# A change to a kernel

A Trainium2 kernel in raw Bass. Each change is traced through the code before it is run; then its result is given, and at the end why.

## The reference

~~~python
import numpy as np
import jax
import jax.numpy as jnp
def _softmax(x, axis=-1):
    return jax.nn.softmax(x, axis=axis)
def _gelu(x):
    return jax.nn.gelu(x, approximate=True)
def _silu(x):
    return jax.nn.silu(x)
def _sigmoid(x):
    return jax.nn.sigmoid(x)
def _layernorm(x, axis=-1, eps=1e-05):
    m = jnp.mean(x, axis=axis, keepdims=True)
    v = jnp.var(x, axis=axis, keepdims=True)
    return (x - m) / jnp.sqrt(v + eps)
def _scatter_add(tgt, idx, src, axis=0):
    return tgt.at[idx].add(src)
def _segment_sum(src, seg, n):
    return jax.ops.segment_sum(src, seg, n)
kernel_name = 'mk_adj_preln_d1_adj_r2_a7ce50'
def setup_inputs(seed: int=0):
    np.random.seed(seed)
    _w = jnp.asarray
    def _rec_inputs():
        import jax
        import jax.numpy as jnp
        _gk = jax.random.key(seed)
        x = -0.0005207 + 1.001 * jax.random.normal(jax.random.fold_in(_gk, 1), (8192, 128), jnp.float32)
        _w = (1.0 + jnp.arange(8192, dtype=jnp.float32)) ** (-0.5)
        _w = _w / _w.mean()
        _pij = jnp.clip(0.000488281 * _w[:, None] * _w[None, :], 0.0, 1.0)
        _a = jax.random.uniform(jax.random.fold_in(_gk, 2), (8192, 8192)) < _pij
        _a = jnp.logical_or(_a, jnp.eye(8192, dtype=bool))
        _af = _a.astype(jnp.float32)
        _af = _af * jax.random.uniform(jax.random.fold_in(_gk, 3), (8192, 8192), jnp.float32, 0.05, 1)
        adj = _af
        return (x, adj)
    x, adj = _rec_inputs()
    def _L0_gnn_setup():
        import jax, jax.numpy as jnp
        import numpy as np
        N = 4096
        D_IN = 128
        D_OUT = 128
        key = jax.random.key(seed)
        k1, k2, k3 = jax.random.split(key, 3)
        x = jax.random.normal(k1, (N, D_IN), dtype=jnp.float32)
        adj = jax.random.uniform(k2, (N, N), dtype=jnp.float32)
        W = jax.random.normal(k3, (D_OUT, D_IN), dtype=jnp.float32) * (1.0 / np.sqrt(D_IN))
        return {'x': x, 'adj': adj, 'W': W}
    _L0_gnn_all = _L0_gnn_setup()
    _L0_gnn_in = {k: v for k, v in _L0_gnn_all.items() if k in ('W',)}
    del _L0_gnn_all
    return {'x': x, 'adj': adj, 'L0_gnn_W': _L0_gnn_in['W']}
def reference(x, adj, L0_gnn_W):
    import jax
    import jax.numpy as jnp
    def _L0_gnn_ref(x, adj, W):
        import jax, jax.numpy as jnp
        import numpy as np
        N = 4096
        D_IN = 128
        D_OUT = 128
        A_hat = adj + jnp.eye(adj.shape[0], dtype=adj.dtype)
        d_inv_sqrt = jnp.sum(A_hat, axis=1) ** (-0.5)
        A_norm = d_inv_sqrt[:, None] * A_hat * d_inv_sqrt[None, :]
        support = x @ W.T
        out = A_norm @ support
        return jax.nn.relu(out)
    h = jnp.maximum(_layernorm(x, axis=-1), 0.0)
    x = x + _L0_gnn_ref(h, adj, L0_gnn_W)
    return x
_drawn_inputs = setup_inputs
def setup_inputs(seed=0):
    import zlib
    import numpy as np
    out = dict(_drawn_inputs(seed))
    spreads = {}
    factors = {}
    for name, (base, spread) in spreads.items():
        noise = np.random.default_rng([zlib.crc32(name.encode()), seed]).standard_normal(out[name].shape)
        drawn = base * np.exp(spread * noise) if base else spread * noise
        out[name] = jnp.asarray(drawn.astype(out[name].dtype))
    for name, factor in factors.items():
        out[name] = (out[name] * factor).astype(out[name].dtype)
    return out
~~~

## The kernel

This version passes the check below. Lines that stand in the diff are not repeated here, as marked.

~~~python
import concourse.bass as bass
from concourse import mybir
from contextlib import ExitStack
F32 = mybir.dt.float32
ALU = mybir.AluOpType
ACT = mybir.ActivationFunctionType
AXX = mybir.AxisListType.X
P = 128
# ... lines 9 to 24 stand in the diff
        self.block, self.summed = kind != "far", kind != "again"
        self.chunk = 0
class Plan:
    def __init__(self, G):
        self.G = G
        last_kept = [min(g + BANDS[g], G - 1) for g in range(G)]
        near_left = [list(range(last_kept[g] + 1)) for g in range(G)]
        again_left = [list(range(last_kept[g] + 1, G)) for g in range(G)]
        self.far_chunks = []
        far_left = []
        for g in range(G):
            wide = (G - 1 - last_kept[g])
            cuts = [c * wide // (-(-wide // SUB)) for c in range(-(-wide // SUB) + 1)] if wide else [0]
            self.far_chunks.append(len(cuts) - 1)
            row = []
            for a in range(SUB):
                for k in range(len(cuts) - 1):
                    r = Load("far", g, last_kept[g] + 1 + cuts[k], a, (cuts[k + 1] - cuts[k]) * B)
                    r.chunk = k
                    row.append(r)
            far_left.append(row)
        far_unsummed = [len(row) for row in far_left]
        unsummed = [0] * G
        rows_left = [G] * G
        self.loads, self.blocks, self.sessions, self.slots, self.parked_rows = [], [], [], [], []
        events, later = [], []
        ready = [None] * G
        begun = [False] * G
        slot_busy = [None] * SLOTS
        slot_free_at = [0.0] * SLOTS
        flight, to_add, to_sum, waiting, units = [], [], [], [], []
        act_jobs, dve_jobs, pe_jobs, pool_jobs = [], [], [], []
        holder = {}
# ... lines 58 to 69 stand in the diff
            later.append((at, n, what))
        def summed(n, at):
            i = self.loads[n].strip
            unsummed[i] -= 1
            if not (unsummed[i] or near_left[i]):
                pe_jobs.append((at + US_LAG, US_MIX, "mix", i))
        def end_session(i, at):
            s = holder.pop(i)
            if not rows_left[i]:
                s["how"] = "gather"
                dve_jobs.append((at, 0.7, "gather", s["no"]))
            elif i in parked:
                s["how"] = "merge"
                dve_jobs.append((at, 0.7, "merge", s["no"]))
            else:
                s["how"] = "park"
                parked.add(i)
                self.parked_rows.append(i)
                act_jobs.append((at, 0.6, "park", s["no"]))
        def may(what, arg):
            if what == "gather":
                return total_free <= t
            if what == "project":
                return aux_free <= t
            if what == "mix":
# ... lines 95 to 101 stand in the diff
                    return jobs.pop(k)
            return None
        while len(self.blocks) < G * G or dve_jobs or act_jobs or pe_jobs or pool_jobs or holder:
            t += step
            assert t < 3000
            for x in [x for x in later if x[0] <= t]:
                later.remove(x)
                k = self.slots[x[1]]
                slot_busy[k].discard(x[2])
                if not slot_busy[k]:
                    slot_busy[k] = None
                    slot_free_at[k] = t
            for x in [x for x in flight if x[0] <= t]:
                flight.remove(x)
                n = x[1]
                r = self.loads[n]
                if r.kind == "first":
                    to_add.append(n)
                if r.kind == "far":
                    to_sum.append(n)
                elif r.strip != r.column:
                    waiting.append((n, t + 0.1))
            if len(hidden_at) < min(g + 1, G) and (not hidden_at or hidden_at[-1] and hidden_at[-1] <= t):
                put(t, "x", len(hidden_at))
                dve_jobs.append((t + 8, 2.4, "normalise", len(hidden_at)))
                hidden_at.append(None)
# ... lines 128 to 135 stand in the diff
                if run in choice:
# ... lines 137 to 157 stand in the diff
                    self.slots.append(slot)
                    put(t, "fetch", n)
                    dma = max(dma, t - step) + US_MB * r.columns / (4 * B if r.kind == "far" else B)
                    slot_busy[slot] = {k for k, on in (("multiply", r.block), ("sum", r.summed)) if on}
                    self.loads.append(r)
                    if r.kind == "first":
                        unsummed[r.strip] += 1
                    flight.append((dma + US_LAND, n))
            if pool <= t:
                job = pick(pool_jobs)
                if job:
                    _, took, what, arg = job
                    put(t, what, arg)
                    pool = max(pool, t - step) + took
                    if what == "eye":
                        waiting.append((arg, pool + 0.1))
                    elif what == "scale":
                        act_jobs.append((pool + US_LAG, US_HIDDEN, "hidden", arg))
            if dve <= t:
                job = pick(dve_jobs)
                if job:
                    _, took, what, arg = job
                    put(t, what, arg)
                    dve = max(dve, t - step) + took
# ... lines 182 to 189 stand in the diff
                        normal_at[arg] = dve + 1.5
                    elif what == "merge" or what == "gather":
                        s = self.sessions[arg]
                        bank_free.append((dve, s["bank"], s))
                        if what == "gather":
                            total_free = float("inf")
                            gathered.append((dve, s["row"]))
                            pe_jobs.append((dve + 0.8, 1.6, "project", s["row"]))
                elif to_add:
                    n = to_add.pop(0)
                    r = self.loads[n]
                    put(t, "reduce", n)
                    start = max(dve, t - step)
                    dve = start + US_FIRST + (US_ADD if begun[r.strip] else 0.0)
                    begun[r.strip] = True
                    release(n, "sum", start + 1.3)
                    summed(n, dve)
                    if r.strip == r.column:
                        pool_jobs.append((start + 1.4, US_EYE, "eye", n))
            if act <= t:
                job = pick(act_jobs)
                if job:
                    _, took, what, arg = job
                    put(t, what, arg)
                    act = max(act, t - step) + took
                    if what == "park":
                        s = self.sessions[arg]
# ... lines 217 to 223 stand in the diff
                    n = to_sum.pop(0)
                    r = self.loads[n]
                    put(t, "sum", n)
                    act = max(act, t - step) + 0.3 + r.columns / 1200
                    release(n, "sum", act)
                    far_unsummed[r.strip] -= 1
                    if not far_unsummed[r.strip]:
                        dve_jobs.append((act + US_LAG, 0.5, "far", r.strip))
            units += [x for x in waiting if ready[self.loads[x[0]].column] is not None
                      and max(ready[self.loads[x[0]].column], x[1]) <= t]
            waiting = [x for x in waiting if x not in units]
            if pe <= t:
                job = pick(pe_jobs)
                open_bank = [b for b in bank_free if b[0] <= t]
                able = [x for x in units if self.loads[x[0]].strip in holder] if not open_bank else units
                if job:
                    _, took, what, arg = job
                    put(t, what, arg)
# ... lines 242 to 250 stand in the diff
                elif able:
                    x = able[0]
                    units.remove(x)
                    n = x[0]
                    i = self.loads[n].strip
                    if i not in holder:
                        open_bank.sort(key=lambda b: b[0])
                        bank_free.remove(open_bank[0])
                        s = dict(no=len(self.sessions), row=i, bank=open_bank[0][1], former=open_bank[0][2],
                                 begin=len(self.blocks))
                        self.sessions.append(s)
                        holder[i] = s
                    s = holder[i]
                    s["end"] = len(self.blocks)
                    put(t, "block", len(self.blocks))
                    self.blocks.append((n, s))
                    pe = max(pe, t - step) + US_BLOCK
                    release(n, "multiply", pe)
                    rows_left[i] -= 1
                    if not rows_left[i]:
                        end_session(i, pe + 0.2)
            for i in list(holder):
                idle = not any(self.loads[x[0]].strip == i for x in units)
                soon = any(self.loads[x[0]].strip == i and ready[self.loads[x[0]].column] is not None for x in waiting)
                soon = soon or any(self.loads[n].strip == i and self.loads[n].block
                                   and ready[self.loads[n].column] is not None for _, n in flight)
                if len(holder) == NACC and idle and not soon and i < G - 1 and not any(b[0] <= t + 4 for b in bank_free):
                    end_session(i, max(t, pe) + 0.2)
        self.x_after = [0, 0] + [k + 1 for k, (_, row) in enumerate(gathered) if row in parked]
        assert len(self.x_after) >= G
        for k, (_, row) in enumerate(gathered):
            after = self.x_after[k]
            put(gathered[after - 1][0] if after else max(ready), "again_x", row)
        self.timeline = [what for _, _, what in sorted(events)]
        self.us = t
def gcn_kernel(nc, x, adj, adj_t, wT, out):
    G = x.shape[0]
    D = P
    EPS = 1e-5
    plan = Plan(G)
    loads, blocks, timeline = plan.loads, plan.blocks, plan.timeline
    adj_rows = adj.rearrange("(g a p) e -> g a p e", a=SUB, p=P)
    ctx = ExitStack()
    with ctx:
        def sb(name, shape, dt=F32):
            return ctx.enter_context(nc.sbuf_tensor(name, shape, dt))
        def pb(name):
            return ctx.enter_context(nc.psum_tensor(name, [P, B], F32))
        def sem(name):
            return ctx.enter_context(nc.semaphore(name))
        parks = [e[1] for e in timeline if e[0] == "park"]
        merges = [e[1] for e in timeline if e[0] == "merge"]
        gathers = [e[1] for e in timeline if e[0] == "gather"]
        row_of = [s["row"] for s in plan.sessions]
        parked_rows = plan.parked_rows
# ... lines 306 to 312 stand in the diff
        factor = sb("factor", [P, G, SUB])
        minus_half = sb("minus_half", [P, SUB])
        ones = sb("ones", [P, 1])
# ... lines 316 to 322 stand in the diff
        minus_mean = sb("minus_mean", [P, SUB])
        rstd = sb("rstd", [P, SUB])
# ... lines 325 to 331 stand in the diff
        aux = pb("aux")
        landed = [sem(f"landed{k}") for k in range(SLOTS)]
        w_in = sem("w_in")
# ... lines 335 to 340 stand in the diff
        multiplied = sem("multiplied")
        far_summed = sem("far_summed")
        halved = sem("halved")
        folded = sem("folded")
        row_added = sem("row_added")
        far_reduced = sem("far_reduced")
        far_total_ready = sem("far_total_ready")
        mixed = sem("mixed")
        degree_ready = sem("degree_ready")
        factor_ready = sem("factor_ready")
        scale_ready = sem("scale_ready")
        parked_ready = sem("parked_ready")
        merged_ready = sem("merged_ready")
        stats_ready = sem("stats_ready")
        moments_ready = sem("moments_ready")
        var_ready = sem("var_ready")
        rstd_ready = sem("rstd_ready")
# ... lines 358 to 363 stand in the diff
        slots = plan.slots
        uses, former = [], []
        for n, k in enumerate(slots):
            uses.append(slots[:n].count(k))
            former.append(max((m for m in range(n) if slots[m] == k), default=None))
        far_no, half_no, block_no, eye_no = {}, {}, {}, {}
        row_adds = [0] * G
        added = 0
        for e in timeline:
            if e[0] == "sum":
                far_no[e[1]] = len(far_no) + 1
            elif e[0] == "reduce":
                half_no[e[1]] = len(half_no) + 1
                added += 1
                row_adds[loads[e[1]].strip] = added
            elif e[0] == "eye":
                eye_no[e[1]] = len(eye_no) + 1
            elif e[0] == "block":
                block_no[blocks[e[1]][0]] = e[1] + 1
        def there(eng, n):
            eng.wait_ge(landed[slots[n]], 16 * (uses[n] + 1))
        def slot_free(eng, n):
            m = former[n]
            if m in far_no:
                eng.wait_ge(far_summed, far_no[m])
            if m in half_no:
                eng.wait_ge(halved, half_no[m])
            if m in block_no:
                eng.wait_ge(multiplied, block_no[m])
        def row_sums(g):
            return S[:, g].rearrange("p t d -> p (t d)")
        def parked_there(eng, k):
            row = row_of[k]
            eng.wait_ge(parked_ready, parked_rows.index(row) + 1)
            earlier = [m for m in merges if row_of[m] == row and m < k]
            if earlier:
                eng.wait_ge(merged_ready, merges.index(earlier[-1]) + 1)
        block = ctx.enter_context(nc.Block())
        @block.sync
        def _(sp):
            for e in timeline:
                if e[0] == "fetch":
                    n = e[1]
                    r = loads[n]
                    if former[n] is not None:
                        slot_free(sp, n)
                    to = slot[slots[n]][:].rearrange("p t i -> p (t i)")
                    if r.block:
                        sp.dma_start(to, adj_t[r.strip, r.column]).then_inc(landed[slots[n]], 16)
                    else:
# ... lines 414 to 419 stand in the diff
            nc.gpsimd.memset(ident[:], 0.0).then_inc(consts_ready, 1)
            nc.gpsimd.memset(minus_half[:], -0.5).then_inc(consts_ready, 1)
            nc.gpsimd.memset(ones[:], 1.0).then_inc(consts_ready, 1)
            pool.wait_ge(consts_ready, 3)
            nc.gpsimd.affine_select(out=ident[:], in_=ident[:], compare_op=ALU.not_equal, fill=1.0, base=0,
                                    pattern=[[-1, P]], channel_multiplier=1).then_inc(ident_ready, 1)
            pool.wait_ge(ident_ready, 1)
            again = stores = 0
            for e in timeline:
                if e[0] == "eye":
                    n = e[1]
                    pool.wait_ge(halved, half_no[n])
                    for t in range(SUB):
                        own = slot[slots[n]][:, t, t * P:(t + 1) * P]
                        last = nc.gpsimd.tensor_tensor(out=own, in0=own, in1=ident[:], op=ALU.add)
# ... lines 435 to 452 stand in the diff
                    pool.wait_ge(var_ready, g + 1)
                    if g >= 1:
                        pool.wait_ge(scale_ready, g)
                    nc.gpsimd.tensor_tensor(out=rstd[:], in0=variance[:], in1=minus_half[:],
                                            op=ALU.pow).then_inc(rstd_ready, 1)
                    pool.wait_ge(rstd_ready, g + 1)
                    nc.gpsimd.tensor_tensor(out=shift[:], in0=minus_mean[:], in1=rstd[:],
                                            op=ALU.mult).then_inc(shift_ready, 1)
                elif e[0] == "scale":
                    g = e[1]
                    pool.wait_ge(degree_ready, g + 1)
                    nc.gpsimd.tensor_tensor(out=factor[:, g, :], in0=degree[:], in1=minus_half[:],
                                            op=ALU.pow).then_inc(factor_ready, 1)
# ... lines 466 to 476 stand in the diff
            for e in timeline:
                if e[0] == "sum":
                    n = e[1]
                    r = loads[n]
                    there(act, n)
                    if r.strip >= 2:
                        act.wait_ge(far_total_ready, r.strip - 1)
                    piece = slot[slots[n]][:].rearrange("p t i -> p (t i)")[:, 0:r.columns]
                    nc.scalar.activation(piece, piece, ACT.Copy,
                                         accum_out=far_sums[:, r.strip % 2, r.part, r.chunk:r.chunk + 1]).then_inc(
                        far_summed, 1)
                elif e[0] == "park":
                    s = plan.sessions[e[1]]
                    act.wait_ge(multiplied, s["end"] + 1)
                    nc.scalar.copy(parked[:, parked_rows.index(s["row"]), :],
                                   acc[s["bank"]][:]).then_inc(parked_ready, 1)
                elif e[0] == "hidden":
# ... lines 494 to 539 stand in the diff
                    dve.wait_ge(x_in, 16 * (g + 1))
                    for s in range(SUB):
                        last = nc.vector.bn_stats(stats[:, s, :], xg[:, s, :])
                    last.then_inc(stats_ready, 1)
                    dve.wait_ge(stats_ready, g + 1)
                    for s in range(SUB):
                        last = nc.vector.bn_aggr(moments[:, s, :], stats[:, s, :])
                    last.then_inc(moments_ready, 1)
                    dve.wait_ge(moments_ready, g + 1)
                    if g >= 1:
                        dve.wait_ge(shift_ready, g)
                    nc.vector.tensor_scalar(minus_mean[:], moments[:, :, 0], -1.0, None, ALU.mult)
                    nc.vector.tensor_scalar(variance[:], moments[:, :, 1], EPS, None, ALU.add).then_inc(var_ready, 1)
                elif e[0] == "far":
                    g = e[1]
                    chunks = plan.far_chunks[g]
                    if g >= 2:
                        dve.wait_ge(degree_ready, g - 1)
                    if chunks:
                        dve.wait_ge(far_summed, max(far_no[n] for n in far_no if loads[n].strip == g))
                        nc.vector.tensor_reduce(far_total[:, g % 2], far_sums[:, g % 2, :, 0:chunks], AXX,
                                                ALU.add).then_inc(far_reduced, 1)
                        far_folds += 1
                        dve.wait_ge(far_reduced, far_folds)
                        nc.vector.tensor_scalar(far_total[:, g % 2], far_total[:, g % 2], 1.0, None,
                                                ALU.add).then_inc(far_total_ready, 1)
                    else:
                        nc.vector.memset(far_total[:, g % 2], 1.0).then_inc(far_total_ready, 1)
                elif e[0] == "degree":
                    g = e[1]
                    dve.wait_ge(mixed, g + 1)
                    dve.wait_ge(far_total_ready, g + 1)
                    if g >= 1:
                        dve.wait_ge(factor_ready, g)
# ... lines 574 to 583 stand in the diff
                    dve.wait_ge(multiplied, s["end"] + 1)
                    parked_there(dve, e[1])
                    home = parked[:, parked_rows.index(s["row"]), :]
                    nc.vector.tensor_tensor(out=home, in0=acc[s["bank"]][:], in1=home,
                                            op=ALU.add).then_inc(merged_ready, 1)
# ... lines 589 to 603 stand in the diff
            fins = 0
            for e in timeline:
                if e[0] == "block":
                    k = e[1]
                    n, s = blocks[k]
                    r = loads[n]
                    if k == s["begin"] and s["former"]:
                        former_session = s["former"]
                        if former_session["how"] == "park":
                            pe.wait_ge(parked_ready, parks.index(former_session["no"]) + 1)
                        elif former_session["how"] == "merge":
# ... lines 615 to 625 stand in the diff
                elif e[0] == "mix":
                    g = e[1]
                    pe.wait_ge(row_added, row_adds[g])
                    if g == 0:
                        pe.wait_ge(consts_ready, 3)
                    else:
                        pe.wait_ge(degree_ready, g)
                    for a in range(SUB):
                        last = nc.tensor.matmul(aux[:, a:a + 1], row_sums(g)[:, a * P:(a + 1) * P], ones[:],
# ... lines 635 to 650 stand in the diff
    import concourse.bacc as bacc
    from concourse.bass_utils import run_bass_kernel_spmd
    nc = bacc.Bacc("TRN2", target_bir_lowering=False, num_devices=1, dynamic_dma_scratch_size=1024)
    G = x.shape[0] // B
    arrays = {"x": np.ascontiguousarray(x.reshape(G, SUB, P, P).transpose(0, 2, 1, 3)),
              "adj": np.ascontiguousarray(adj),
              "adj_t": np.ascontiguousarray(adj.reshape(G, B, G, SUB, P).transpose(0, 2, 4, 3, 1)).reshape(
                  G, G, P, SUB * B),
              "w": np.ascontiguousarray(L0_gnn_W.T)}
    aps = [nc.dram_tensor(n, a.shape, mybir.dt.from_np(a.dtype), kind="ExternalInput").ap() for n, a in arrays.items()]
    out = nc.dram_tensor("out", arrays["x"].shape, F32, kind="ExternalOutput").ap()
    gcn_kernel(nc, *aps, out)
    result = run_bass_kernel_spmd(nc, [arrays], core_ids=[0]).results[0]["out"]
    return result.transpose(0, 2, 1, 3).reshape(x.shape)
~~~

## The check

Each version is built for the chip and then run in the instruction-level simulator with its race detector on. The run must end, and the outputs must be finite and agree with the reference within bounds. A version can fail by a data race, a semaphore race, a deadlock, NaN or inf, wrong values, a read of memory that it has not written, or a refusal by the build. The simulator fills memory that was never written with NaN and refuses most reads of bytes that still belong to an earlier tile.

## Change 1, to the kernel above

~~~diff
--- before.py
+++ after.py
@@ -9,16 +9,17 @@
 SUB = 4
 B = P * SUB
 BANDS = (3,) * 16
-SLOTS = 18
+SLOTS = 19
 NACC = 7
 BACKLOG = (5,) * 16
 KEEP_FREE = 1
 LEAST = (2,) * 17
-US_MB = 2.8
-US_LAND = 2.2
+FAR_LAST = (0,) * 16
+SOON = 1
+US_START, US_MB, US_LAND = 0.7, 2.52, 2.3
 US_BLOCK = 3.45
-US_FIRST, US_ADD, US_LAG = 2.1, 0.7, 0.2
-US_MIX, US_DEGREE, US_SCALE, US_HIDDEN, US_EYE = 1.0, 0.4, 1.7, 2.1, 2.1
+US_FIRST, US_ADD, US_LAG = 2.05, 0.75, 0.15
+US_MIX, US_DEGREE, US_SCALE, US_HIDDEN, US_EYE = 1.0, 0.3, 1.6, 1.8, 3.8
 class Load:
     def __init__(self, kind, strip, column, part, columns):
         self.kind, self.strip, self.column, self.part, self.columns = kind, strip, column, part, columns
@@ -58,12 +59,13 @@
         bank_free = [(0.0, b, None) for b in range(NACC)]
         parked = set()
         hidden_at, normal_at, gathered = [], {}, []
-        t, step = 8.0, 0.1
+        t, step = US_START, 0.1
         dma = t
         act = dve = pe = pool = 0.0
         g, run = 0, None
         total_free = aux_free = 0.0
         dve_jobs += [(t, 0.4, "far", h) for h in range(G) if not far_left[h] and h < 2]
+        mixed_at, far_at, degrees = {}, {}, 0
         def put(at, *what):
             events.append((at, len(events), what))
         def release(n, what, at):
@@ -95,7 +97,11 @@
                 return aux_free <= t
             if what == "scale":
                 return normal_at.get(arg, 1e9) <= t
+            if what == "far":
+                return degrees >= arg - 1
             return True
+        def known(b):
+            return ready[b] is not None or SOON and not near_left[b] and not far_left[b]
         def pick(jobs):
             for k, job in enumerate(jobs):
                 if job[0] <= t and may(job[2], job[3]):
@@ -128,8 +134,8 @@
             if dma <= t and None in slot_busy:
                 while g < G and not (near_left[g] or far_left[g]):
                     g += 1
-                ahead = len(units) + sum(ready[self.loads[x[0]].column] is not None for x in waiting) + sum(
-                    self.loads[n].block and ready[self.loads[n].column] is not None for _, n in flight)
+                ahead = len(units) + sum(known(self.loads[x[0]].column) for x in waiting) + sum(
+                    self.loads[n].block and known(self.loads[n].column) for _, n in flight)
                 r = None
                 choice = [("first", h) for h in range(g, G if g >= G - 1 else G - 1)]
                 choice += [("again", i) for i in range(min(g + 1, G))]
@@ -137,21 +143,22 @@
                     choice = [run] + choice
                 for k, (kind, i) in enumerate(choice):
                     left = again_left[i] if kind == "again" else near_left[i]
-                    known = [b for b in left if ready[b] is not None]
-                    if known and ((kind, i) == run or len(known) >= min(len(left), LEAST[g])):
-                        r = Load(kind, i, known[0], 0, B)
+                    usable = [b for b in left if known(b)]
+                    if usable and ((kind, i) == run or len(usable) >= min(len(left), LEAST[g])):
+                        r = Load(kind, i, usable[0], 0, B)
                         break
                 if not (r and (g == G or ahead < BACKLOG[g])):
-                    if g < G and far_left[g]:
+                    fresh = [b for b in near_left[g] if not known(b)] if g < G else []
+                    if g < G and far_left[g] and not (FAR_LAST[g] and fresh):
                         r = far_left[g][0]
-                    elif g < G and [b for b in near_left[g] if ready[b] is None]:
-                        r = Load("first", g, [b for b in near_left[g] if ready[b] is None][0], 0, B)
-                if r and r.block and ready[r.column] is None and slot_busy.count(None) < KEEP_FREE:
+                    elif fresh:
+                        r = Load("first", g, fresh[0], 0, B)
+                if r and r.block and not known(r.column) and slot_busy.count(None) < KEEP_FREE:
                     r = None
                 if r:
                     left = {"far": far_left, "again": again_left, "first": near_left}[r.kind][r.strip]
                     left.remove(r if r.kind == "far" else r.column)
-                    if r.block and ready[r.column] is not None:
+                    if r.block and known(r.column):
                         run = (r.kind, r.strip)
                     n = len(self.loads)
                     slot = min((k for k in range(SLOTS) if slot_busy[k] is None), key=lambda k: slot_free_at[k])
@@ -182,8 +189,15 @@
                     if what == "add":
                         aux_free = dve + 0.3
                         put(dve + 1.0, "store", arg)
+                    elif what == "far":
+                        far_at[arg] = dve
+                        if arg in mixed_at:
+                            dve_jobs.append((max(dve, mixed_at[arg]), US_DEGREE, "degree", arg))
                     elif what == "degree":
                         aux_free = dve + 0.1
+                        degrees += 1
+                        if arg + 2 < G and not self.far_chunks[arg + 2]:
+                            dve_jobs.append((dve, 0.4, "far", arg + 2))
                         pool_jobs.append((dve + US_LAG, US_SCALE, "scale", arg))
                     elif what == "normalise":
                         put(dve, "spread", arg)
@@ -217,7 +231,7 @@
                         bank_free.append((act, s["bank"], s))
                     elif what == "hidden":
                         hidden_at[arg] = act
-                        ready[arg] = act + US_LAG
+                        ready[arg] = act - took + 0.6
                     elif what == "finish":
                         dve_jobs.append((act + 0.3, 0.8, "add", arg))
                 elif to_sum:
@@ -242,9 +256,9 @@
                     pe = max(pe, t - step) + took
                     aux_free = float("inf")
                     if what == "mix":
-                        dve_jobs.append((pe + US_LAG, US_DEGREE, "degree", arg))
-                        if arg + 2 < G and not self.far_chunks[arg + 2]:
-                            dve_jobs.append((pe + 2 * US_LAG, 0.4, "far", arg + 2))
+                        mixed_at[arg] = pe + US_LAG
+                        if arg in far_at:
+                            dve_jobs.append((max(far_at[arg], mixed_at[arg]), US_DEGREE, "degree", arg))
                     else:
                         total_free = pe
                         act_jobs.append((pe + US_LAG, 1.6, "finish", arg))
@@ -306,7 +320,7 @@
         slot = [sb(f"slot{k}", [P, SUB, B]) for k in range(SLOTS)]
         S = sb("S", [P, G, SUB, D])
         parked = sb("parked", [P, len(parked_rows), B])
-        halves = [sb(f"halves{k}", [P, 2, B]) for k in range(2)]
+        halves = sb("halves", [P, 2, B])
         far_sums = sb("far_sums", [P, 2, SUB, max(plan.far_chunks)])
         far_total = sb("far_total", [P, 2, SUB])
         degree = sb("degree", [P, SUB])
@@ -316,7 +330,7 @@
         ident = sb("ident", [P, P])
         w_t = sb("w_t", [P, D])
         xg = sb("xg", [P, SUB, D])
-        total = sb("total", [P, B])
+        total = halves[:, 1]
         stats = sb("stats", [P, SUB, 6])
         moments = sb("moments", [P, SUB, 2])
         variance = sb("variance", [P, SUB])
@@ -325,7 +339,7 @@
         shift = sb("shift", [P, SUB])
         scale = sb("scale", [P, SUB])
         bias = sb("bias", [P, SUB])
-        x_out = [xg[:], halves[0][:, 0].rearrange("p (t d) -> p t d", t=SUB)]
+        x_out = [xg[:], halves[:, 0].rearrange("p (t d) -> p t d", t=SUB)]
         x_out += [parked[:, parked_rows.index(row_of[gathers[k - 1]]), :].rearrange("p (t d) -> p t d", t=SUB)
                   for k in plan.x_after[2:]]
         acc = [pb(f"acc{r}") for r in range(NACC)]
@@ -335,6 +349,7 @@
         x_in = sem("x_in")
         x_out_in = [sem(f"x_out_in{k}") for k in range(G)]
         stored = sem("stored")
+        last_stored = sem("last_stored")
         consts_ready = sem("consts_ready")
         ident_ready = sem("ident_ready")
         eye_added = sem("eye_added")
@@ -358,6 +373,7 @@
         shift_ready = sem("shift_ready")
         s_ready = sem("s_ready")
         total_ready = sem("total_ready")
+        last_total = sem("last_total")
         projected = sem("projected")
         relu_ready = sem("relu_ready")
         fin_ready = sem("fin_ready")
@@ -414,6 +430,10 @@
                         first = r.column * B
                         sp.dma_start(to[:, 0:r.columns], adj_rows[r.strip, r.part][:, first:first + r.columns]).then_inc(
                             landed[slots[n]], 16)
+            last_row = [e[1] for e in timeline if e[0] == "store"][-1]
+            sp.wait_ge(fin_ready, G)
+            sp.dma_start(out[last_row], x_out[G - 1]).then_inc(last_stored, 16)
+            sp.wait_ge(last_stored, 16)
         @block.gpsimd
         def _(pool):
             pool.dma_start(w_t[:], wT[:, :]).then_inc(w_in, 16)
@@ -435,18 +455,19 @@
                     last.then_inc(eye_added, 1)
                 elif e[0] == "x":
                     if e[1] >= 1:
-                        pool.wait_ge(s_ready, e[1])
+                        pool.wait_ge(s_ready, SUB * e[1])
                     pool.dma_start(xg[:], x[e[1]]).then_inc(x_in, 16)
                 elif e[0] == "again_x":
                     if again == 0:
-                        pool.wait_ge(s_ready, G)
+                        pool.wait_ge(s_ready, SUB * G)
                     if plan.x_after[again]:
                         pool.wait_ge(total_ready, plan.x_after[again])
                     pool.dma_start(x_out[again], x[e[1]]).then_inc(x_out_in[again], 16)
                     again += 1
                 elif e[0] == "store":
-                    pool.wait_ge(fin_ready, stores + 1)
-                    pool.dma_start(out[e[1]], x_out[stores]).then_inc(stored, 16)
+                    if stores < G - 1:
+                        pool.wait_ge(fin_ready, stores + 1)
+                        pool.dma_start(out[e[1]], x_out[stores]).then_inc(stored, 16)
                     stores += 1
                 elif e[0] == "spread":
                     g = e[1]
@@ -466,11 +487,11 @@
                     pool.wait_ge(factor_ready, g + 1)
                     pool.wait_ge(shift_ready, g + 1)
                     if g >= 1:
-                        pool.wait_ge(s_ready, g)
+                        pool.wait_ge(s_ready, SUB * g)
                     nc.gpsimd.tensor_tensor(out=scale[:], in0=rstd[:], in1=factor[:, g, :], op=ALU.mult)
                     nc.gpsimd.tensor_tensor(out=bias[:], in0=shift[:], in1=factor[:, g, :],
                                             op=ALU.mult).then_inc(scale_ready, 1)
-            pool.wait_ge(stored, 16 * G)
+            pool.wait_ge(stored, 16 * (G - 1))
         @block.scalar
         def _(act):
             fins = 0
@@ -494,46 +515,41 @@
                     g = e[1]
                     act.wait_ge(scale_ready, g + 1)
                     for s in range(SUB):
-                        last = nc.scalar.activation(S[:, g, s, :], xg[:, s, :], ACT.Relu, bias=bias[:, s:s + 1],
-                                                    scale=scale[:, s:s + 1])
-                    last.then_inc(s_ready, 1)
+                        nc.scalar.activation(S[:, g, s, :], xg[:, s, :], ACT.Relu, bias=bias[:, s:s + 1],
+                                             scale=scale[:, s:s + 1]).then_inc(s_ready, 1)
                 elif e[0] == "finish":
                     i = e[1]
-                    act.wait_ge(projected, fins + 1)
                     for s in range(SUB):
                         part = aux[:, s * D:(s + 1) * D]
-                        last = nc.scalar.activation(part, part, ACT.Relu, scale=factor[:, i, s:s + 1])
-                    last.then_inc(relu_ready, 1)
+                        act.wait_ge(projected, SUB * fins + s + 1)
+                        nc.scalar.activation(part, part, ACT.Relu, scale=factor[:, i, s:s + 1]).then_inc(relu_ready, 1)
                     fins += 1
         @block.vector
         def _(dve):
+            parts = [slice(a, a + 1) for a in range(SUB)]
             begun = [0] * G
             rounds = folds = fins = adds = far_folds = 0
-            halves_used = [0, 0]
             for e in timeline:
                 if e[0] == "reduce":
                     n = e[1]
                     g = loads[n].strip
                     there(dve, n)
-                    two = halves[rounds % 2]
-                    if halves_used[rounds % 2]:
-                        dve.wait_ge(row_added, halves_used[rounds % 2])
-                    nc.vector.tensor_tensor(out=two[:], in0=slot[slots[n]][:, 0:2], in1=slot[slots[n]][:, 2:4],
+                    if rounds:
+                        dve.wait_ge(row_added, rounds)
+                    nc.vector.tensor_tensor(out=halves[:], in0=slot[slots[n]][:, 0:2], in1=slot[slots[n]][:, 2:4],
                                             op=ALU.add).then_inc(halved, 1)
                     dve.wait_ge(halved, rounds + 1)
                     if begun[g]:
-                        nc.vector.tensor_tensor(out=two[:, 0], in0=two[:, 0], in1=two[:, 1],
+                        nc.vector.tensor_tensor(out=halves[:, 0], in0=halves[:, 0], in1=halves[:, 1],
                                                 op=ALU.add).then_inc(folded, 1)
                         folds += 1
                         dve.wait_ge(folded, folds)
-                        dve.wait_ge(row_added, begun[g])
-                        nc.vector.tensor_tensor(out=row_sums(g), in0=row_sums(g), in1=two[:, 0],
+                        nc.vector.tensor_tensor(out=row_sums(g), in0=row_sums(g), in1=halves[:, 0],
                                                 op=ALU.add).then_inc(row_added, 1)
                     else:
-                        nc.vector.tensor_tensor(out=row_sums(g), in0=two[:, 0], in1=two[:, 1],
+                        nc.vector.tensor_tensor(out=row_sums(g), in0=halves[:, 0], in1=halves[:, 1],
                                                 op=ALU.add).then_inc(row_added, 1)
                     rounds += 1
-                    halves_used[(rounds - 1) % 2] = rounds
                     begun[g] = rounds
                 elif e[0] == "normalise":
                     g = e[1]
@@ -574,10 +590,13 @@
                     nc.vector.tensor_tensor(out=degree[:], in0=aux[:, 0:SUB], in1=far_total[:, g % 2],
                                             op=ALU.add).then_inc(degree_ready, 1)
                 elif e[0] == "add":
-                    dve.wait_ge(relu_ready, adds + 1)
                     dve.wait_ge(x_out_in[adds], 16)
-                    nc.vector.tensor_tensor(out=x_out[adds], in0=aux[:].rearrange("p (t d) -> p t d", t=SUB),
-                                            in1=x_out[adds], op=ALU.add).then_inc(fin_ready, 1)
+                    for part in parts if adds == G - 1 else [slice(0, SUB)]:
+                        dve.wait_ge(relu_ready, SUB * adds + part.stop)
+                        last = nc.vector.tensor_tensor(out=x_out[adds][:, part],
+                                                       in0=aux[:].rearrange("p (t d) -> p t d", t=SUB)[:, part],
+                                                       in1=x_out[adds][:, part], op=ALU.add)
+                    last.then_inc(fin_ready, 1)
                     adds += 1
                 elif e[0] == "merge":
                     s = plan.sessions[e[1]]
@@ -589,15 +608,22 @@
                 elif e[0] == "gather":
                     s = plan.sessions[e[1]]
                     if fins >= 1:
-                        dve.wait_ge(projected, fins)
+                        dve.wait_ge(projected, SUB * fins)
                     dve.wait_ge(multiplied, s["end"] + 1)
-                    if s["row"] in parked_rows:
+                    if s["row"] in parked_rows and fins == G - 1:
                         parked_there(dve, e[1])
-                        nc.vector.tensor_tensor(out=total[:], in0=acc[s["bank"]][:],
+                        for a in range(SUB):
+                            at = slice(a * P, (a + 1) * P)
+                            nc.vector.tensor_tensor(out=total[:, at], in0=acc[s["bank"]][:, at],
+                                                    in1=parked[:, parked_rows.index(s["row"]), at],
+                                                    op=ALU.add).then_inc(total_ready if a == SUB - 1 else last_total, 1)
+                    elif s["row"] in parked_rows:
+                        parked_there(dve, e[1])
+                        nc.vector.tensor_tensor(out=total, in0=acc[s["bank"]][:],
                                                 in1=parked[:, parked_rows.index(s["row"]), :],
                                                 op=ALU.add).then_inc(total_ready, 1)
                     else:
-                        nc.vector.tensor_copy(total[:], acc[s["bank"]][:]).then_inc(total_ready, 1)
+                        nc.vector.tensor_copy(total, acc[s["bank"]][:]).then_inc(total_ready, 1)
                     fins += 1
         @block.tensor
         def _(pe):
@@ -615,11 +641,11 @@
                             pe.wait_ge(merged_ready, merges.index(former_session["no"]) + 1)
                         else:
                             pe.wait_ge(total_ready, gathers.index(former_session["no"]) + 1)
-                    pe.wait_ge(s_ready, r.column + 1)
                     there(pe, n)
                     if r.column == r.strip:
                         pe.wait_ge(eye_added, eye_no[n])
                     for t in range(SUB):
+                        pe.wait_ge(s_ready, SUB * r.column + t + 1)
                         last = nc.tensor.matmul(acc[s["bank"]][:], S[:, r.column, t, :], slot[slots[n]][:, t],
                                                 start=k == s["begin"] and t == 0, stop=k == s["end"] and t == SUB - 1)
                     last.then_inc(multiplied, 1)
@@ -635,16 +661,21 @@
                                                 start=True, stop=True)
                     last.then_inc(mixed, 1)
                 elif e[0] == "project":
-                    pe.wait_ge(total_ready, fins + 1)
+                    in_parts = fins == G - 1 and e[1] in parked_rows
+                    if not in_parts:
+                        pe.wait_ge(total_ready, fins + 1)
                     if fins == 0:
                         pe.wait_ge(degree_ready, G)
                         pe.wait_ge(w_in, 16)
                     else:
                         pe.wait_ge(fin_ready, fins)
                     for s in range(SUB):
-                        last = nc.tensor.matmul(aux[:, s * D:(s + 1) * D], total[:, s * P:(s + 1) * P], w_t[:],
-                                                start=True, stop=True)
-                    last.then_inc(projected, 1)
+                        if in_parts and s < SUB - 1:
+                            pe.wait_ge(last_total, s + 1)
+                        elif in_parts:
+                            pe.wait_ge(total_ready, G)
+                        nc.tensor.matmul(aux[:, s * D:(s + 1) * D], total[:, s * P:(s + 1) * P], w_t[:],
+                                         start=True, stop=True).then_inc(projected, 1)
                     fins += 1
 def kernel(x, adj, L0_gnn_W):
     import numpy as np
~~~

### Trace

1. The diff in order.
- Constants: `SLOTS` goes 18 to 19, new `FAR_LAST`, `SOON` and retimed costs. These are planner inputs.
- Planner: `known()` lets a column be loaded before it is ready. "far" is gated by `degrees`, "degree" waits for both far and mix, and `ready` is set earlier.
- Buffers: `halves` becomes one [P, 2, B] tensor, `total` becomes `halves[:, 1]`, and `x_out[1]` becomes `halves[:, 0]`.
- Semaphores: `last_stored` and `last_total` are new. `s_ready`, `projected` and `relu_ready` now count four per round.
- SP stores the last row; Pool stores G-1 rows.
- ACT hidden and finish, the DVE add and gather, and the PE block and project work in quarters.

2. Space. Here G is 16. A slot takes 4*512*4 = 8192 bytes per partition, so 19 take 155648. `S` is 16*4*128*4 = 32768. `halves` drops from 2*4096 to 4096 and the separate 2048-byte `total` disappears, which frees 6144 bytes. The net growth is 2048. `parked` depends on the plan, with at most 15 rows because idle sessions end only for `i < G - 1`: 30720. With `xg` 2048, `ident` 512 and `w_t` 512 the sum is 226304 bytes, plus some hundreds for the small tensors. Active SBUF is 229376 bytes, and the builder's scratch is set to 1024, leaving 228352. The worst row count fits, if narrowly.

3. Does one `halves` buffer lose a wait? Reduce round 0 writes both halves, waits `halved` 1, and increments `row_added` to 1. Round 1 waits `row_added >= 1` before overwriting. A strip already begun waits `halved` 2, folds in place, waits `folded`, and adds into `row_sums(g)`. The removed `row_added, begun[g]` is covered because `begun[g] <= rounds`. The last round has the same wait.

4. Can `total` or `x_out[1]` overwrite a live reduction? A gather waits `multiplied, s["end"] + 1`. Its row holds a block for each of 16 columns, so PE has passed `s_ready` 64. That goes back through `scale_ready`, `factor_ready`, `degree_ready` and `mixed` to `pe.wait_ge(row_added, row_adds[g])` for every strip, so no reduction remains. The load into `x_out[1]` follows Pool's `s_ready, SUB * G`, with the same chain. The two occupy different halves of the tensor.

5. Hidden quarters. ACT increments `s_ready` after each activation: strip 0 gives 1..4, strip 15 gives 61..64. PE waits `SUB * r.column + t + 1`, thus 1 for column 0 quarter 0 and 64 for the last. Pool's xg reload waits `SUB * e[1]`, all four reads of the preceding group. Scale and bias overwrite wait `SUB * g`. The counts agree, and the bank-reuse waits still stand before the first matmul.

6. Last gather. DVE at `fins == G - 1` adds four quarters: `last_total` 1, 2, 3 and then `total_ready` to 16. PE's `in_parts` uses the same condition and waits 1, 2, 3 and G. If the row was never parked, both use the whole-tile branch. Earlier gathers wait `projected, SUB * fins`, so PE has read the former `total`.

7. Does the final store have its data? SP waits `fin_ready, G`. The quarter adds put the increment on the last of them, and the VectorE queue is strict FIFO. SP then waits `last_stored` 16. Pool waits 16*15. Both match the DMAs issued.

8. Planner order. Could "far" of an empty strip come before its predecessor, shifting `far_total_ready`? Strip 12 is the first empty one, queued after degree 10, while strip 11's sums are on ACT. Each degree is still planned after its own far. Whether the two swap depends on the planner's timings; no deadlock follows from the printed lines, since jobs are emitted after their producers.

9. Now `aux`. It is one [P, 512] fp32 tensor: 2048 bytes, one PSUM bank on all four quadrants. Formerly the four project matmuls ended with one `projected` increment, and ACT waited for it before touching `aux`. Now each matmul carries `.then_inc(projected, 1)`.

Take the first project. Matmul 0 writes columns 0..127 and raises `projected` to 1. PE has no further wait before matmul 1 into columns 128..255 when `fins` is 0. ACT's `act.wait_ge(projected, SUB * fins + s + 1)` is met at 1, so its Relu reads and writes columns 0..127 of the same bank. Does any wait hold matmul 1, 2 or 3 until that Relu ends? PE's only waits are `total_ready`, `degree_ready`, `w_in` before the loop, and in the last round `last_total`. None comes from ACT.

The bytes are disjoint, so no value is overwritten. The bank is nevertheless shared: the Trainium skill's PSUM page says that a TensorE write and a ScalarE access to one bank and quadrant at once raise `PSUM_COLLISION`, disjoint columns included, and asks for guards by bank.

10. Does it recur? A middle round, fins 7, has ACT waiting for 29 while matmuls for 30..32 run: the same pair. The last round adds a second: DVE's quarter add waits `relu_ready` 61 and reads columns 0..127 of `aux`, while ACT may be on quarter 1 of that bank, with only `projected` before it. ACT and DVE collide there also.

11. Remaining accesses. Repeated `start=True` in `aux` clears only the written-bits, and no group accumulates there. The next project waits `fin_ready, fins`, so rounds do not overlap. The last gather reads an accumulator bank that no later block takes.

12. Weighing: slots, aliases and counts close. The unordered PE/ACT accesses to the `aux` bank occur in every project round, starting with the first, and the DVE/ACT pair comes later. The forecast is a PSUM bank conflict; what remains open is whether the detector judges by bank or by bytes, since by bytes alone the version would be clean.

Verdict before the run: it fails with a data race (chance of passing: 40 in 100).

### Result

The version failed with a data race.

~~~text
PsumBankConflict: PSUM bank conflict (core 0): Activation READ(aux) and the earlier PE WRITE(aux) both use PSUM bank 7, partitions 0-31, and nothing orders them: the earlier instruction is PE instruction #780 and engine Activation is only synchronized with PE instructions through #777.
Prior Instruction I-5402 :  PE Matmult out=[dt.float32@aux_set+384:[[512, 128], [1, 128]]] in=[dt.float32@w_t_set:[[128, 128], [1, 128]], dt.float32@halves_set+896:[[1024, 128], [1, 128]]] start_tensor_calc=True stop_tensor_calc=True tile_size=(128, 128) tile_position=(0, 0)  update:S[projected]++1
Current Instruction I-1669 : ACT Activation wait:S[projected]>=1 out=[dt.float32@aux_set:[[512, 128], [1, 128]]] in=[dt.float32@aux_set:[[512, 128], [1, 128]], 0, dt.float32@factor_set+48:[[64, 128], [1, 1]], 0] func=ActivationFunctionType.Relu  update:S[relu_ready]++1
~~~

## Trying a fix

Step 9 found it: Activation's wait `projected >= 1` reaches PE #777, while quarter 3 of the first project, #780 into `aux_set+384`, still writes bank 7. Activation must wait for all four matmuls. Step 10's DVE quarter add needs all four `relu_ready` increments for the same reason.

~~~diff
--- before.py
+++ after.py
@@ -522,5 +522,5 @@
                     for s in range(SUB):
                         part = aux[:, s * D:(s + 1) * D]
-                        act.wait_ge(projected, SUB * fins + s + 1)
+                        act.wait_ge(projected, SUB * fins + SUB)
                         nc.scalar.activation(part, part, ACT.Relu, scale=factor[:, i, s:s + 1]).then_inc(relu_ready, 1)
                     fins += 1
@@ -593,5 +593,5 @@
                     dve.wait_ge(x_out_in[adds], 16)
                     for part in parts if adds == G - 1 else [slice(0, SUB)]:
-                        dve.wait_ge(relu_ready, SUB * adds + part.stop)
+                        dve.wait_ge(relu_ready, SUB * adds + SUB)
                         last = nc.vector.tensor_tensor(out=x_out[adds][:, part],
                                                        in0=aux[:].rearrange("p (t d) -> p t d", t=SUB)[:, part],
~~~

Each user of the `aux` bank now starts after the former one's last access: ACT at `projected` 4 to 64, DVE at `relu_ready` 4 to 64, and PE's next round behind `fin_ready`. The totals match four increments per round, and space is unchanged. The quarter gather reads another bank, so it stays. The remaining risk is a fault later in the run, in the aliased `halves` or the final store, that the first message hid; the traced waits speak against it. Chance of passing: 88 in 100.

The patched version passed the check.

The passing run confirms the cure of the race in the `aux` bank, though the patched version was not run on a chip. ACT needs all four `projected` increments because all quarters share one bank, so the patch adds no needless order there. It gives up the overlap of PE, ACT and the last DVE adds by quarter; those adds stay split. No run tested the `relu_ready` hunk alone. The printed code shows no other place to mend.

## Why change 1 failed

The deciding rule, from the message and the Trainium skill's PSUM page: guard by bank and quadrant, not by address. Before the change, the one `projected` increment stood on the last matmul and ACT waited `projected, fins + 1`, which protected these lines.

A chip's result can be harmed wherever the two accesses meet in time: the PSUM page reports an error status, wrong reads and dropped ScalarE writes for TensorE writes against ScalarE accesses, disjoint columns included (TensorE against a ScalarE write there tried on one host only).

The trace in hindsight. The forecast was right, and steps 9 and 10 decided it. Step 9 found that no PE wait came from ACT and that `aux` is a single bank, and placed the clash in the first project round, which the message confirms. Its list of PE's "only waits" leaves out `pe.wait_ge(fin_ready, fins)` of the later rounds, which step 11 names and which orders a project only after the round before it. Step 8 rested partly on the planner's timings, as it said. The doubt in step 12, "by bank or by bytes", is settled: by bank and partitions, since the reported columns are disjoint. The space sum of step 2, 226304 bytes, is consistent with the kernel reaching the simulator. Step 10's second fault, DVE reading quarter 0 at `relu_ready` 61 while ACT works on quarter 1, was never reported; the patched version lacks it, because each of the last adds waits for `SUB * adds + SUB`.

To carry over. When one completion increment over several matmuls is split so that a reader can start earlier, check whether the remaining matmuls write the same PSUM bank and quadrant that the reader touches. Disjoint columns do not separate them.
